# A change to a kernel

A Trainium2 kernel in raw Bass. Each change is traced through the code before it is run; then its result is given, and at the end why.

## The inputs

From the reference program:

~~~python
kernel_name = 'mk_gnn_ffn_d2_gnn_r8_2f459b'
~~~

The reference program's inputs, by name, type and shape:

~~~text
x: float32 [6250, 256]
src: int32 [200000]
dst: int32 [200000]
L0_gnn_W: float32 [256, 256]
L0_gnn_attn_l: float32 [4, 64]
L0_gnn_attn_r: float32 [4, 64]
L0_gnn_bias: float32 [256]
L0_ffn_gate_w: float32 [256, 8]
L0_ffn_gate_b: float32 [8]
L0_ffn_w1: float32 [8, 256, 1024]
L0_ffn_b1: float32 [8, 1024]
L0_ffn_w2: float32 [8, 1024, 256]
L0_ffn_b2: float32 [8, 256]
L1_gnn_W0: float32 [256, 256]
L1_gnn_b0: float32 [256]
L1_gnn_g0: float32 [256]
L1_gnn_bt0: float32 [256]
L1_gnn_W1: float32 [256, 256]
L1_gnn_b1: float32 [256]
L1_gnn_g1: float32 [256]
L1_gnn_bt1: float32 [256]
L1_ffn_Wr: float32 [256, 8]
L1_ffn_br: float32 [8]
L1_ffn_ln_g: float32 [8, 256]
L1_ffn_ln_b: float32 [8, 256]
L1_ffn_W1: float32 [8, 256, 1024]
L1_ffn_b1: float32 [8, 1024]
L1_ffn_W2: float32 [8, 1024, 256]
L1_ffn_b2: float32 [8, 256]
~~~

## The kernel

This version passes the check below. Parts that the changes do not touch are left out, as marked.

~~~python
import math
from contextlib import ExitStack
import numpy as np
import concourse.bass as bass
from concourse import mybir
F32 = mybir.dt.float32
I32 = mybir.dt.int32
BF16 = mybir.dt.bfloat16
F16 = mybir.dt.float16
F32R = mybir.dt.float32r
ALU = mybir.AluOpType
ACT = mybir.ActivationFunctionType
AX_X = mybir.AxisListType.X
RMAX = bass.bass_isa.ReduceOp.max
P = 128
D = 256
# ... lines 17 to 20 left out
TB = 7
# ... lines 22 to 27 left out
EB = 256
NB = math.ceil(E / EB)
NBP = NB + 2
UN = 16
GS = 8
RB = 4
# ... lines 34 to 41 left out
assert UN % GS == 0 and GS % RB == 0 and UN % (2 * NS) == 0
PCH = math.ceil(PAIRS / P)
PCOL = PCH * P
AW = 264
GW = D + HEADS
# ... lines 47 to 87 left out
assert NVB * VB == NBP * EB and NVB <= P
assert KEYS <= 512 and BP % OR == 0 and UW >= PG and UNITS % UR == 0
assert NG * TB == NT
CT = 7
NC = NT // CT
CW = CT * P
assert NC * CT == NT and NC % 2 == 1
def wait(eng, sem, value):
    if isinstance(value, int) and value <= 0:
        return
    eng.wait_ge(sem, value)
# ... lines 99 to 104 left out
        self.eng, self.sem, self.n = eng, sem, 0
# ... lines 106 to 109 left out
def build(nc, x, src, dst, g0_w, g0_al, g0_ar, g0_bias, f0_gw, f0_gb, f0_w1, f0_b1, f0_w2, f0_b2,
# ... lines 111 to 114 left out
    src_cols = nc.dram_tensor("src_cols", [P, PCOL * 2], I32).ap()
    dst_cols = nc.dram_tensor("dst_cols", [P, PCOL * 2], F32).ap()
    near_rows = nc.dram_tensor("near_rows", [PAIRS * EB], F16).ap()
    table0 = nc.dram_tensor("table0", [NT * P, AW], F32).ap()
    counts = nc.dram_tensor("counts", [VT * P, AT], F16).ap()
# ... lines 120 to 125 left out
    with ExitStack() as ctx:
# ... lines 127 to 130 left out
        def sem(name):
            taken.append(nc.alloc_semaphore(name=name))
            return taken[-1]
        def reuse_semaphores():
            nc.clear_and_free_semaphores(taken)
            taken.clear()
# ... lines 137 to 148 left out
        acc = acc_flat.rearrange("p (t d) -> p t d", t=NT)
        acc_x = room(AW)
        src_sb = room(PCOL * 2).bitcast(I32)
        dst_sb = room(PCOL * 2)
        onehot = room(GS * EB).rearrange("p (u j n) -> p u j n", u=GS, j=2)
        got = room(GS * 2 * AW).rearrange("p (u j n) -> p u j n", u=GS, j=2)
        msg = room(RB * 2 * AW).rearrange("p (u j n) -> p u j n", u=RB, j=2)
# ... lines 156 to 172 left out
        assert send_at + 2 * 2 * TB * RW <= ARENA
        zeros_at = (NT + 1) * AW + 4 * PCOL + GS * EB + 2 * GS * AW + 2 * RB * AW + P
        parts = nc.alloc_sbuf_tensor_at("parts", [P, NT * 2 * D], F32R, offset=arena_at).ap()
        ring_at = NT * 2 * D
        a_ring = arena[:, ring_at:ring_at + AT // 2].bitcast(F16).rearrange("p (c n) -> p c n", c=NC)
# ... lines 178 to 185 left out
        iota_n = sb("iota_n", [P, P])
        rings = sb("rings", [P, TB * (D + AW)])
        y_ring = rings[:, 0:TB * D].rearrange("p (t d) -> p t d", t=TB)
        yt_ring = sb("yt_ring", [P, 3, D])
        stage_flat = rings[:, TB * D:]
        stage = stage_flat.rearrange("p (t d) -> p t d", t=TB)
        onehot_t = stage_flat[:, 0:TR * P].bitcast(BF16).rearrange("p (u e) -> p u e", u=TR)
        near_bc = dst_sb[:, 0:NS * EB].bitcast(F16).rearrange("p (s u e) -> p s u e", s=NS, u=2)
        hmid = rings[:, 0:2 * FF].rearrange("p (s c n) -> p s c n", s=2, c=FC)
        x_in = rings[:, 2 * FF:2 * FF + 2 * RW].rearrange("p (s d) -> p s d", s=2)
        y_at = 2 * FF + 2 * RW
        y_out = rings[:, y_at:y_at + 2 * D].rearrange("p (s d) -> p s d", s=2)
        y_near = rings[:, y_at + 2 * D:y_at + 3 * D]
        y_mask = rings[:, y_at + 3 * D:y_at + 4 * D].bitcast(I32)
        y_zero = rings[:, y_at + 4 * D:y_at + 4 * D + 1]
        ticket = rings[:, y_at + 4 * D + 1:y_at + 4 * D + 5].rearrange("p (s n) -> p s n", s=2)
        spare = rings[:, y_at + 4 * D + 5:y_at + 4 * D + 6]
        assert y_at + 4 * D + 6 <= TB * (D + AW)
# ... lines 204 to 209 left out
        assert used[0] <= wgcn_at
        a_wide = sb("a_wide", [P, 2 * CW], F32R)
        centre, total, squares = (rings[:, n * D:(n + 1) * D] for n in range(3))
        own_row = rings[:, 3 * D:5 * D].rearrange("p (u d) -> p u d", u=2)
        square = rings[:, 5 * D:7 * D].rearrange("p (u d) -> p u d", u=2)
# ... lines 215 to 228 left out
        idx_ring = sb("idx_ring", [P, 2 * GS], I32)
# ... lines 230 to 239 left out
        def pair_of(i, u):
            return UN // 2 * i + u // 2 + HALF * (u % 2)
# ... lines 242 to 246 left out
        with nc.Block() as block:
            @block.gpsimd
            def _(pool):
# ... lines 250 to 258 left out
                link(pool.iota(iota_n[:, :], pattern=[[1, P]], base=0, channel_multiplier=0,
# ... lines 260 to 294 left out
        def count_plan():
# ... lines 296 to 299 left out
            block16 = tmp(AT).bitcast(F16).rearrange("p (u a n) -> p u a n", u=2, a=NT)
            lanes16 = tmp(P * LB // 2).bitcast(F16).rearrange("p (n u) -> p n u", u=LB)
            bcols16 = tmp(BCOL // 2).bitcast(F16)
            both = tmp(VT * P // 2)
            kcols16 = both[:, 0:BCOL // 2].bitcast(F16)
# ... lines 305 to 314 left out
            assert at[0] <= NT * AW
            at[0] = (NT + 1) * AW + 4 * PCOL
            onehot_at = at[0]
            onehot16 = onehot.rearrange("p u j n -> p (u j n)").bitcast(BF16).rearrange(
                "p (u j n w) -> p u j n w", u=GS, j=2, w=2)
            tmp(GS * EB + GS * 2 * AW)
            msg_at = at[0]
            oh_b = onehot.rearrange("p u j n -> p (u j n)")[:, 0:OR * P // 2].bitcast(BF16).rearrange(
# ... lines 323 to 332 left out
            assert 2 * BCOL <= AT
# ... lines 334 to 336 left out
            assert max(at[0], gat_at) <= er_at
            ptab = arena[0:1, ARENA - BP:].bitcast(I32)
            assert ARENA - BP >= lists_end
            piota, bad = rings[:, 0:BCOL], rings[:, 0:BCOL]
            blank = rings[:, BCOL:BCOL + KEYS // 2].bitcast(BF16)
            keys16 = rings[:, BCOL + KEYS // 2:BCOL + KEYS // 2 + KB * KEYS // 2].bitcast(F16).rearrange(
                "p (n u) -> p n u", u=KB)
            assert BCOL + (KB + 1) * KEYS // 2 <= TB * (D + AW)
# ... lines 345 to 352 left out
            assert ROWS[-1][2] > 0 and 512 * len(ROWS) >= BCOL
# ... lines 354 to 357 left out
            def count_dve(dve):
# ... lines 359 to 367 left out
                    link(dve.tensor_tensor(later[0:NVB, :, :],
                                           iota_n[0:NVB, :].unsqueeze(1).broadcast_to([NVB, VT, P]),
                                           th_t[0:NVB, :].unsqueeze(2).broadcast_to([NVB, VT, P]), ALU.is_ge))
# ... lines 371 to 403 left out
                    link(dve.tensor_copy(lanes16, iota_n[:, :].unsqueeze(2).broadcast_to([P, P, LB])))
# ... lines 405 to 425 left out
                    pe.wait_ge(v_, mark["last"])
                    for h in range(4):
                        last = pe.matmul(psum[h][:, 0:Q], ones[0:1, :], last_f[:, h * Q:(h + 1) * Q],
                                         start=True, stop=True)
                    last.then_inc(pe_, 1)
                    pe.wait_ge(v_, mark["later"])
                    for t in range(VT):
                        last = pe.matmul(psum[4][:, t:t + 1], later[0:NVB, t, :], ones16[0:NVB, :],
                                         start=True, stop=True)
                    last.then_inc(pe_, 1)
                    pe.wait_ge(v_, mark["ind"])
                    def counted(g):
                        return (ones16 if g else first16)[0:height(g), :]
                    for k in range(BK):
                        for g in range(WG):
                            last = pe.matmul(psum[5][:, k:k + 1], ind[0:height(g), g, k * P:(k + 1) * P], counted(g),
                                             start=(g == 0), stop=(g == WG - 1))
                    last.then_inc(pe_, 1)
                    pe.wait_ge(v_, mark["real"])
                    for b, n, w in ROWS:
                        for g in range(WG):
                            pe.matmul(psum[b][0:1, 0:w], counted(g), ind[0:height(g), g, 512 * n:512 * n + w],
                                      start=(g == 0), stop=(g == WG - 1))
                    for g in range(WG):
                        last = pe.matmul(psum[4 if g < 4 else 7][0:1, (g % 4) * P:(g % 4 + 1) * P], pstart[:, g:g + 1],
                                         ident[:, :], start=True, stop=True)
                    last.then_inc(pe_, 1)
            def count_rows(pool):
                    link = Chain(pool, c_)
                    def count(out, pattern, step):
                        link(pool.iota(out, pattern=pattern, base=0, channel_multiplier=step,
                                       allow_small_or_imprecise_dtypes=True))
                    count(crow, [[1, NVB], [0, VB // CH]], 0)
                    count(pnum, [[0, 1]], 1)
                    count(vlow, [[P, VT]], 0)
                    count(wnum, [[P, WG]], 1)
                    count(wlow, [[WIN * P, WG]], WIN)
                    count(pcol, [[P, BK]], 1)
                    count(piota, [[1, BCOL]], 0)
                    count(kiota, [[1, KEYS]], 0)
            def fetch_pairs(pool):
                    for k in range(BK):
                        for a, table in ((src_i, src_pad), (dst_i, dst_pad)):
                            pool.indirect_dma_start(out=by_pair(a)[:, k, :], out_offset=None,
                                                    in_=table.rearrange("(b e) -> b e", e=CH),
                                                    in_offset=bass.IndirectOffsetOnAxis(ap=cidx[:, k:k + 1], axis=0)
                                                    ).then_inc(g_, 16)
                    pool.wait_ge(g_, 32 * BK)
            def attend():
# ... lines 475 to 482 stand in the diff
                s_ld = {u: sem(f"{tag}_ld{u}") for u in KEPT}
                s_keep = [sem(f"{tag}_keep{r}") for r in range(GS)]
# ... lines 485 to 493 stand in the diff
                mark_at = [(4 + u % 2) * 512 + 511 for u in range(UN)]
                banks_w = [psum[u % 2][:, 0:2 * HEADS].rearrange("p (j h) -> p j h", j=2) for u in range(UN)]
                assert mw < 512
                def cook_dve(dve):
                    link = Chain(dve, v_)
                    link(dve.tensor_copy(rel, dst_i))
                    link(dve.tensor_tensor(by_pair(rel), by_pair(rel),
                                           lowcol.unsqueeze(2).broadcast_to([P, BK, CH]), ALU.subtract))
                    link(dve.tensor_scalar(bf_i, src_i, P - 1, None, ALU.bitwise_and))
                    link(dve.tensor_copy(bf, bf_i))
                    link(dve.tensor_scalar(src_i, src_i, ~127, None, ALU.bitwise_and))
                    link(dve.tensor_copy(srcf, src_i))
                    link(dve.scalar_tensor_tensor(out=srcf, in0=srcf, scalar=WIN / P, in1=rel,
                                                  op0=ALU.mult, op1=ALU.add))
                    link(dve.tensor_scalar(bad, rel, float(WIN), None, ALU.is_ge))
                    link(dve.scalar_tensor_tensor(out=bad, in0=rel, scalar=0.0, in1=bad, op0=ALU.is_lt, op1=ALU.add))
                    link(dve.scalar_tensor_tensor(out=srcf, in0=bad, scalar=8192.0, in1=srcf,
                                                  op0=ALU.mult, op1=ALU.add))
                    mark["pairs"] = link.n
                    link(dve.memset(blank, 0.0))
                    link(dve.tensor_copy(keys16, kiota.unsqueeze(2).broadcast_to([P, KEYS, KB])))
                    mark["cooked"] = link.n
                    dve.tensor_scalar(near16, dst_sb, 16384.0, None, ALU.min).then_inc(s_near, 1)
                    for n in range(2 * BK):
                        k, a = n // 2, n % 2
                        dve.wait_ge(pe_, 1 + n)
                        dve.tensor_scalar((kcols16, bcols16)[a][:, k * P:(k + 1) * P], psum[n % 8][:, 0:P], 16384.0, None,
                                          ALU.min).then_inc(t_, 1)
                def cook_pe(pe):
                    pe.wait_ge(v_, mark["pairs"])
                    for n in range(2 * BK):
                        k, a = n // 2, n % 2
                        if n >= 8:
                            pe.wait_ge(t_, n - 7)
                        pe.transpose(psum[n % 8][:, 0:P], by_pair((srcf, bf)[a])[:, k, :],
                                     ident[:, :]).then_inc(pe_, 1)
                hot, done, copied, zeroed = (sem("fill_" + n) for n in ("hot", "done", "copied", "zeroed"))
                clear = sem("clear")
                stored = [sem(f"fill_stored{u}") for u in range(2)]
                by_bank = psum_all[:, :].rearrange("p (b n) -> p b n", b=8)
                def unit(u):
                    r = u % UR
                    return by_bank[:, UW * r:UW * (r + 1), 0:KEYS]
                def load_many(eng, table, lo, n, low, high, why=None):
                    return nc.values_load_multi_w_load_instructions(
                        table[0:1, lo:lo + n], engines=(eng,), min_val=low, max_val=high,
                        skip_runtime_bounds_check_because=why)[1]
                def fill_dve(dve):
                        dve.wait_ge(t_, 2 * BK)
                        for p in range(BP):
                            if p % LB == 0:
                                if p >= OR:
                                    dve.wait_ge(done, (p - OR + LB) // PG)
                                dve.tensor_tensor(oh_b[:, p // LB % (OR // LB), :, :], lanes16,
                                                  bcols16[:, p:p + LB].unsqueeze(1).broadcast_to([P, P, LB]), ALU.is_equal)
                            if p % KB == 0:
                                last = dve.tensor_tensor(oh_k[:, p // KB % (OR // KB), :, :], keys16,
                                                         kcols16[:, p:p + KB].unsqueeze(1).broadcast_to([P, KEYS, KB]),
# ... lines 552 to 556 left out
                        dve.memset(arena[:, AT:(NT + 1) * AW], 0.0).then_inc(clear, 1)
# ... lines 558 to 578 left out
                def fill_act(act):
# ... lines 580 to 584 left out
                        for u in range(UR):
                            act.wait_ge(t_, 2 * BK)
                            act.copy(unit(u), blank.unsqueeze(1).broadcast_to([P, UW, KEYS])).then_inc(zeroed, 1)
                        for u in range(UNITS):
# ... lines 589 to 594 left out
                            act.copy(block16[:, t % 2, :, j * UW * WIN:(j + 1) * UW * WIN].rearrange(
                                         "p a (b v) -> p b a v", b=UW),
                                     unit(u).rearrange("p b (a v) -> p b a v", v=WIN)).then_inc(copied, 1)
                            if u + UR < UNITS:
                                act.wait_ge(copied, u + 1)
                                act.copy(unit(u), blank.unsqueeze(1).broadcast_to([P, UW, KEYS])).then_inc(zeroed, 1)
# ... lines 601 to 605 left out
                        act.copy(acc_flat[:, 0:AT], blank[:, 0:1].broadcast_to([P, AT])).then_inc(clear, 1)
                def final(i):
                    return isinstance(i, int) and i == STEPS - 1
# ... lines 609 to 616 left out
                        skip_runtime_bounds_check_because="four tile numbers, each a count of at most NT, in six bits each")[1]
                    return lambda u: eng.snap((words[u // 4] // (1 << (6 * (u % 4)))) % 64)
                def fetch(pool, r, pair, landed):
                        for j in range(2):
                            pool.indirect_dma_start(out=got[:, r, j, :], out_offset=None, in_=table0,
                                                    in_offset=bass.IndirectOffsetOnAxis(
                                                        ap=src_sb[:, 2 * pair + j:2 * pair + j + 1], axis=0)
                                                    ).then_inc(landed, 16)
                def fetch_edges(pool):
                        for n in range(NKEPT):
                            turn, r = divmod(n, GS)
                            i, k = divmod(n, len(KEPT))
                            wait(pool, s_st[r], 16 * turn)
                            fetch(pool, r, pair_of(i, KEPT[k]), s_keep[r])
                        for i in range(STEPS):
                            for u in LIVE:
                                if i == 0 and u < GS:
                                    pool.wait_ge(s_st[u], 16 * stores[u])
                                else:
                                    pool.wait_ge(s_m, UN * i + u - GS + 1)
                                fetch(pool, u % GS, pair_of(i, u), s_g[u])
                def keep_sp(sp):
                        for n in range(NKEPT):
                            turn, r = divmod(n, GS)
                            sp.wait_ge(s_keep[r], 32 * (turn + 1))
                            sp.dma_start(edge_rows[n * EB:(n + 1) * EB, :].rearrange("(j p) d -> p j d", p=P),
                                         got[:, r, :, :]).then_inc(s_st[r], 16)
                        for r in range(GS):
                            sp.wait_ge(s_st[r], 16 * stores[r])
                def walk_sp(sp):
                        def load(i, u):
                            wait(sp, s_m, UN * i + u - GS + 1)
                            row = (len(KEPT) * i + KEPT.index(u)) * EB
                            sp.dma_start(got[:, u % GS, :, :], edge_rows[bass.ds(row, EB), :].rearrange(
                                "(j p) d -> p j d", p=P)).then_inc(s_ld[u], 16)
                        def load_row(i, v):
                            wait(sp, s_t, UN * i + 2 * (v - NS) + 2)
                            at_ = (UN // 2 * i + v) * 2 * EB
                            sp.dma_start(near_bc[:, v % NS, :, :].rearrange("p u e -> p (u e)"),
                                         near_rows[bass.ds(at_, 2 * EB)].partition_broadcast(P)).then_inc(s_row[v % NS], 16)
                        sp.wait_ge(s_near, 1)
                        for v in range(2):
                            load_row(0, v)
                        def body(i):
                            for u in range(UN):
                                if u % 2 == 0 and (u + 4 < UN or not final(i)):
                                    v = u // 2 + 2
                                    load_row(i + v // (UN // 2), v % (UN // 2))
                                if u in KEPT:
# ... lines 666 to 676 stand in the diff
                            act.wait_ge(s_z, n + 1)
                            act.activation(z, z, ACT.Relu, scale=-1.0).then_inc(s_low, 1)
                            act.wait_ge(s_low, n + 1)
                            wait(act, s_m, n - 1)
                            act.activation(banks_w[u], z, ACT.Exp, scale=-1.0).then_inc(s_w, 1)
                            wait(act, s_a, n - RB + 1)
                            act.activation(msg[:, u % RB, :, D:GW], z, ACT.Exp, scale=-1.0).then_inc(s_den, 1)
                        def collect(i, u, t):
                            n = UN * i + u
# ... lines 686 to 693 stand in the diff
                        def body(i):
                            tile = tiles_of(act, i * (UN // 4), UN // 4, mybir.EngineType.Activation, tpack_acc)
# ... lines 696 to 710 stand in the diff
                            dve.wait_ge(s_row[v % NS], 16 * (UN // 2 // NS * i + v // NS + 1))
                            wait(dve, s_b, UN * i + u - TR + 1)
                            dve.tensor_scalar(onehot_t[:, u % TR, :], near_bc[:, v % NS, u % 2, :], number[:, 0:1], None,
                                              ALU.is_equal).then_inc(s_t, 1)
                        def score_sum(i, u):
                            zsum = zt[:, u % RB, :, :]
                            dve.wait_ge(s_b, UN * i + u + 1)
                            wait(dve, s_den, UN * i + u - RB + 1)
                            dve.tensor_reduce(zsum, banks_e[u].rearrange("p j k h -> p j h k"), AX_X,
                                              ALU.add).then_inc(s_c, 1)
                        def score_left(i, u):
                            zsum = zt[:, u % RB, :, :]
                            dve.wait_ge(s_c, 2 * (UN * i + u) + 1)
                            if u in KEPT:
                                dve.wait_ge(s_ld[u], 16 * (i + 1))
                            else:
                                dve.wait_ge(s_g[u], 32 * (i + 1))
                            dve.tensor_tensor(zsum, zsum, got[:, u % GS, :, D:AW], ALU.add).then_inc(s_c, 1)
                        def score_max(i, u):
                            dve.wait_ge(s_c, 2 * (UN * i + u) + 2)
                            dve.tensor_tensor(zt[:, u % RB, :, 0:4], zt[:, u % RB, :, 0:4], zt[:, u % RB, :, 4:8],
                                              ALU.max).then_inc(s_z, 1)
                        def messages(i, u):
                            dve.wait_ge(s_w, UN * i + u + 1)
                            wait(dve, s_a, UN * i + u - RB + 1)
                            dve.tensor_tensor(
                                msg[:, u % RB, :, 0:D].rearrange("p j (h d) -> p j h d", h=HEADS),
# ... lines 738 to 745 stand in the diff
                            if u < RB + 1:
                                make_onehot(0, u)
                        for u in range(3):
                            score_sum(0, u)
                            score_left(0, u)
                            score_max(0, u)
                        messages(0, 0)
                        def body(i):
                            for u in range(UN):
                                ahead = (u + 3 < UN or not final(i)) and (i + (u + 3) // UN, (u + 3) % UN)
                                if ahead:
                                    score_sum(*ahead)
                                if u + 1 < UN or not final(i):
                                    messages(i + (u + 1) // UN, (u + 1) % UN)
                                if ahead:
                                    score_left(*ahead)
                                if u + RB + 1 < UN or not final(i):
                                    make_onehot(i + (u + RB + 1) // UN, (u + RB + 1) % UN)
                                if ahead:
                                    score_max(*ahead)
                                if u + TR - 2 < UN or not final(i):
                                    make_turned(i + (u + TR - 2) // UN, (u + TR - 2) % UN)
                        steps(dve, body)
                        dve.wait_ge(s_acc, PAIRS)
                        shared = dve.value_load(tpack[0:1, PAIRS // 4 - 1:PAIRS // 4], min_val=0, max_val=(1 << 24) - 1)
                        cell = arena[:, bass.ds(dve.snap((shared // (1 << 12)) % 64) * AW, mw)]
                        dve.tensor_tensor(cell, cell, acc_x[:, 0:mw], ALU.add)
                def walk_pe(pe):
                        def spread(i, u, t):
                            pe.wait_ge(s_t, UN * i + u + 1)
                            wait(pe, s_z, UN * i + u - 1)
                            for j in range(2):
                                last = pe.matmul(banks_e[u][:, j, :, :].rearrange("p k h -> p (k h)"),
                                                 onehot_t[:, u % TR, j * P:(j + 1) * P],
                                                 arena16[:, bass.ds(t * 24 + parts_at, 24)], start=True, stop=True)
                            last.then_inc(s_b, 1)
                        def add_up(i, u, other):
# ... lines 783 to 789 stand in the diff
                            for j in range(2):
                                last = pe.matmul(banks_a[u][:, 0:mw], onehot[:, u % GS, j, :], msg[:, u % RB, j, 0:mw],
                                                 start=False, stop=False, skip_group_check=True)
                            last.then_inc(s_a, 1)
                        pe.wait_ge(copied, UNITS)
                        pe.wait_ge(s_one, 1)
                        early = pe.value_load(tpack[0:1, 0:1], min_val=0, max_val=(1 << 24) - 1)
                        for u in range(4):
                            spread(0, u, pe.snap((early // (1 << (6 * u))) % 64))
                        def body(i):
                            some = UN // 4 - (1 if final(i) else 0)
                            tile = tiles_of(pe, i * (UN // 4) + 1, some, mybir.EngineType.PE, tpack)
                            flags = pe.value_load(fresh[0:1, bass.ds(i, 1)], min_val=0, max_val=(1 << UN) - 1)
                            for u in range(UN):
                                add_up(i, u, pe.snap((flags // (1 << u)) % 2))
                                if u + 4 < UN or not final(i):
                                    spread(i + (u + 4) // UN, (u + 4) % UN, tile(u))
                        steps(pe, body)
                with nc.Block() as block:
                    @block.vector
                    def _(dve):
                        cook_dve(dve)
                        fill_dve(dve)
                        walk_dve(dve)
                    @block.gpsimd
                    def _(pool):
                        fetch_edges(pool)
                    @block.sync
                    def _(sp):
                        keep_sp(sp)
                        walk_sp(sp)
                    @block.tensor
                    def _(pe):
                        cook_pe(pe)
                        fill_pe(pe)
                        walk_pe(pe)
                    @block.scalar
                    def _(act):
                        fill_act(act)
                        walk_act(act)
            return count_sp, count_rows, count_dve, count_pe, fetch_pairs, attend
        last_i = acc_flat[0:1, 0:NBP].bitcast(I32)
        last_f = acc_flat[0:1, NBP:2 * NBP]
        below = acc_flat[0:P, 2 * NBP:3 * NBP]
        raw = acc_flat[:, 0:2 * PCH * EB].bitcast(I32).rearrange("p (a k e) -> p a k e", a=2, k=PCH)
        cooked = acc_flat[:, 0:2 * PCH * EB].rearrange("p (a k e) -> p a k e", a=2, k=PCH)
        base = 2 * PCH * EB
        assert base >= 3 * NBP
        tlow = acc_flat[:, base:base + 1]
        tnum = acc_flat[:, base + 1:base + 2]
        pstart = acc_flat[:, base + 2:base + 3]
        piota = acc_flat[:, base + 8:base + 8 + PCOL]
        trow = acc_flat[0:1, base + 8:base + 8 + PCOL]
        ind = acc_flat[:, base + 8 + PCOL:base + 8 + 2 * PCOL]
        trow2 = acc_flat[0:1, base + 8 + PCOL:base + 8 + PCOL + PAIRS + 4]
        b2 = base + 8 + 2 * PCOL
# ... lines 846 to 852 left out
        assert b2 + 64 + PAIRS // 4 + PAIRS <= AT + P * LB // 2
        near_st = ind.bitcast(F16).rearrange("p (k e) -> p k e", k=PCH)
# ... lines 855 to 862 left out
        with nc.Block() as block:
# ... lines 864 to 885 left out
            def _(pool):
# ... lines 887 to 891 left out
                link(pool.iota(piota, pattern=[[1, PCOL]], base=0, channel_multiplier=0,
# ... lines 893 to 904 left out
            def _(dve):
# ... lines 906 to 924 left out
                for h in range(2):
                    link(dve.tensor_copy(trow[:, h * (PCOL // 2):(h + 1) * (PCOL // 2)],
                                         psum[3 + h][0:1, 0:PCOL // 2]))
# ... lines 928 to 957 left out
                assert half == STEPS
# ... lines 959 to 976 left out
            def _(pe):
# ... lines 978 to 986 left out
                for h in range(2):
                    last = pe.matmul(psum[3 + h][0:1, 0:PCOL // 2], tile_one[0:NT, 0:1],
                                     ind[0:NT, h * (PCOL // 2):(h + 1) * (PCOL // 2)], start=True, stop=True)
# ... lines 990 to 1032 left out
        def project(tag, width, w_sb, rows_of, evac, load, n_load, before=None, n_before=0, store=None, gather=None):
            s = {n: sem(tag + "_" + n) for n in ("w", "y", "t", "yt", "f", "e", "b", "q", "h", "n")}
            s["out"] = [sem(f"{tag}_out{u}") for u in range(TB)]
            with nc.Block() as block:
# ... lines 1037 to 1059 left out
                def _(act):
# ... lines 1061 to 1064 left out
                    def transposed(i, u):
# ... lines 1066 to 1068 left out
                        act.copy(yt_ring[:, TURN[u], :], psum[TURN[u]][:, 0:D]).then_inc(s["yt"], 1)
# ... lines 1070 to 1146 left out
        def dense_walk(tag, bias, g, bt, wipe):
            a_in, o_pe, o_v, o_r, o_c, o_acc, o_blank, o_wiped, o_k, o_d, o_s, o_sq, o_first, o_mean, o_clear = (
                sem(tag + "_" + n) for n in ("bias", "pe", "v", "r", "c", "acc", "blank", "wiped",
                                             "k", "d", "s", "sq", "first", "mean", "clear"))
            wipe_to = expert_flat.rearrange("(p i j c) -> p i j c", p=P, i=VT // 2, j=4)
            s_a = [sem(f"{tag}_a{c}") for c in range(NC)]
            o_cv, o_used, o_h = (sem(tag + "_" + n) for n in ("cv", "used", "h"))
# ... lines 1154 to 1157 left out
            assert 4 * P + ZCOL <= TB * AW
# ... lines 1159 to 1164 left out
            with nc.Block() as block:
                @block.sync
                def _(sp):
# ... lines 1168 to 1170 left out
                    def body(i):
                        for u in range(2):
                            t = 2 * i + u
                            for c in range(NC):
                                wait(sp, o_cv, NC * (t - 1) + c + 1)
                                sp.dma_start(a_ring[:, c, :],
                                             counts[bass.ds(t * P, P), c * CW:(c + 1) * CW]).then_inc(s_a[c], 16)
                        if wipe:
                            wait(sp, o_blank, 1)
                            sp.dma_start(wipe_to[:, bass.ds(i, 1), :, :].rearrange("p i j c -> p (i j) c"),
                                         blank.unsqueeze(1).broadcast_to([P, 4, ZCOL])).then_inc(o_wiped, 16)
# ... lines 1182 to 1217 left out
                def _(act):
                    def widen(t, u, c):
                        act.wait_ge(s_a[c], 16 * t + 16)
                        wait(act, o_used, NC * t + c - 1)
                        w = (u + c) % 2
                        act.copy(a_wide[:, w * CW:(w + 1) * CW], a_ring[:, c, :]).then_inc(o_cv, 1)
                    def upper_sum(t, u):
                        act.wait_ge(o_used, NC * t + NC)
                        wait(act, o_v, t)
                        act.copy(upper, psum[u][:, 0:D]).then_inc(o_h, 1)
# ... lines 1228 to 1231 left out
                    def body(i):
                        for u in range(2):
                            t = 2 * i + u
                            early = isinstance(t, int)
                            for c in range(NC):
                                widen(t, u, c)
# ... lines 1238 to 1245 left out
                def _(dve):
                    flat = real_of[:, :, :].rearrange("p k t -> p (k t)")
                    def choose(r, u):
                        wait(dve, o_r, r - 1)
                        dve.tensor_scalar(pick[:, u, 0, :], iota_n[:, :], flat[:, bass.ds(r, 1)], None, ALU.is_equal)
                        dve.tensor_scalar(pick[:, u, 1, :], iota_n[:, :], flat[:, bass.ds(r + VT + 1, 1)], None,
# ... lines 1252 to 1304 left out
        def own_peaks():
# ... lines 1306 to 1308 left out
            hot, low = onehot[:, 0, :, :], onehot[:, 1, :, :]
# ... lines 1310 to 1313 left out
            with nc.Block() as block:
# ... lines 1315 to 1330 left out
                def _(dve):
                    def pair(n, own_, t):
# ... lines 1333 to 1338 left out
                        link(dve.tensor_tensor(hot, iota_n[:, :].unsqueeze(1).broadcast_to([P, 2, P]),
                                               dst_sb[:, bass.ds(2 * own_, 2)].unsqueeze(2).broadcast_to([P, 2, P]),
                                               ALU.is_equal))
                        link(dve.tensor_scalar(low, hot, FMAX, -FMAX, ALU.mult, ALU.add))
                        dve.wait_ge(f_g, 32 * n + 32)
                        for j in range(2):
                            for h in range(HEADS):
                                link(dve.scalar_tensor_tensor(
                                    out=masked[:, j, h, :], in0=hot[:, j, :],
                                    scalar=got[:, 0, j, D + h:D + h + 1], in1=low[:, j, :],
# ... lines 1349 to 1357 left out
                    with dve.If(is_wide(dve)):
# ... lines 1359 to 1361 left out
                        with dve.Fori(0, STEPS) as i:
                            for w in range(UN // 4):
                                word = dve.value_load(tpack[0:1, bass.ds(UN // 4 * i + w, 1)],
                                                      min_val=0, max_val=(1 << 24) - 1)
                                for u in range(4):
                                    pair(UN * i + 4 * w + u, pair_of(i, 4 * w + u),
# ... lines 1368 to 1392 left out
        def gat_out_act(act, s, i, u):
# ... lines 1394 to 1396 left out
            act.copy(er_flat[:, bass.ds(k * 8, HEADS)], psum[3 + TURN[u]][:, GW:AW])
            act.copy(stage[:, u, 0:GW], psum[3 + TURN[u]][:, 0:GW]).then_inc(s["e"], 1)
# ... lines 1399 to 1418 left out
        with nc.Block() as block:
# ... lines 1420 to 1425 left out
            def _(dve):
# ... lines 1427 to 1435 left out
                link(dve.tensor_copy(peak, small[:, 8:12].unsqueeze(1).broadcast_to([P, NT, HEADS])))
        own_peaks()
        b_v = sem("b_v")
        with nc.Block() as block:
            @block.vector
            def _(dve):
                link = Chain(dve, b_v)
                er, low = er_u[:, :, 0:4], er_u[:, :, 4:8]
# ... lines 1444 to 1446 left out
                link(dve.scalar_tensor_tensor(out=low, in0=er, scalar=0.2, in1=peak, op0=ALU.mult, op1=ALU.subtract))
# ... lines 1448 to 1455 left out
        class Attended:
# ... lines 1457 to 1465 left out
            def vector_start(self, dve):
                link = Chain(dve, self.set)
                den = acc[:, :, D:GW]
                link(dve.tensor_scalar(den, den, 1e-30, None, ALU.max))
                link(dve.reciprocal(den, den))
                link(dve.tensor_scalar(lnt[:, 3, :], acc[:, :, GW], 1.0, None, ALU.add))
# ... lines 1472 to 1476 left out
            def vector_first(self, dve, g):
                lo, hi = g * TB, (g + 1) * TB
                a, xs = acc[:, lo:hi, 0:D], xres[:, lo:hi, :]
                ah = a.rearrange("p t (h d) -> p t h d", h=HEADS)
                dve.tensor_tensor(ah, ah, acc[:, lo:hi, D:GW].unsqueeze(3).broadcast_to([P, TB, HEADS, HD]),
                                  ALU.mult).then_inc(self.bias, 1)
                dve.wait_ge(self.bias, 2 * g + 1)
                dve.tensor_tensor(a, a, self.bias_row.unsqueeze(1).broadcast_to([P, TB, D]),
# ... lines 1485 to 1502 left out
            def scalar(self, act, g):
# ... lines 1504 to 1507 left out
                act.activation(half, acc[:, g * TB:(g + 1) * TB, 0:D], ACT.Relu, scale=-1.0).then_inc(self.exp, 1)
                act.wait_ge(self.exp, 2 * g + 1)
                act.activation(half, half, ACT.Exp, scale=-1.0).then_inc(self.exp, 1)
        class Normed:
# ... lines 1512 to 1522 left out
            def vector_first(self, dve, g):
                a = xres[:, g * TB:(g + 1) * TB, :]
                dve.tensor_tensor(a, a, scaled_g.unsqueeze(1).broadcast_to([P, TB, D]), ALU.mult).then_inc(self.mul, 1)
                dve.wait_ge(self.mul, 2 * g + 1)
                dve.tensor_tensor(a, a, scaled_b.unsqueeze(1).broadcast_to([P, TB, D]), ALU.add).then_inc(self.mul, 1)
# ... lines 1528 to 1538 left out
        def serve(tag, choices, cap, region, gate, gate_bias, w2, make):
            s_w, s_w2, s_keep, s_y, s_t, s_yt, s_f, s_v, s_a, s_hit, s_pre, s_row, s_slot, s_bn, s_var, s_root, s_ln = (
                sem(tag + "_" + n) for n in ("w", "w2", "keep", "y", "t", "yt", "f", "v", "a", "hit", "pre", "row",
                                             "slot", "bn", "var", "root", "ln"))
# ... lines 1543 to 1555 left out
            oh = [grid() for _ in range(choices)]
# ... lines 1557 to 1563 left out
            assert at[0] <= TB * AW
            scale2, shift2 = lnt[:, 3, :], lnt[:, 4, :]
            def over_e(a):
                return a.unsqueeze(2).broadcast_to([P, TB, NE])
            def over_t(a):
                return a.unsqueeze(1).broadcast_to([P, TB, NE])
# ... lines 1570 to 1575 left out
            with nc.Block() as block:
                @block.sync
                def _(sp):
                    sp.dma_start(gate_w[:, :, :], gate.rearrange("(c k) n -> k c n", c=KC)).then_inc(s_w, 16)
                    sp.dma_start(gate_b[:, :], gate_bias.partition_broadcast(P)).then_inc(s_w, 16)
# ... lines 1581 to 1597 left out
                def _(act):
                    def gate_in(t):
# ... lines 1600 to 1603 left out
                        else:
                            wait(act, s_t, t - TB + 1)
# ... lines 1606 to 1616 left out
                    def turned(t):
                        act.wait_ge(s_t, t + 1)
                        wait(act, s_f, t - 2)
                        act.copy(yt_ring[:, t % 3, :], psum[t % 3][:, 0:D]).then_inc(s_yt, 1)
# ... lines 1621 to 1629 left out
                    for g in range(NG):
                        lo = g * TB
                        for u in range(TB):
# ... lines 1633 to 1635 left out
                            if u == 2 and g:
                                act.wait_ge(s_hit, 2 * g - 1)
                                act.activation(probs, probs, ACT.Exp).then_inc(s_a, 1)
# ... lines 1639 to 1647 left out
                    act.activation(probs, probs, ACT.Exp).then_inc(s_a, 1)
                @block.tensor
                def _(pe):
                    pe.wait_ge(s_w, 32)
                    def turn(t):
# ... lines 1653 to 1657 left out
                        last.then_inc(s_t, 1)
# ... lines 1659 to 1666 left out
                    def counted(g):
# ... lines 1668 to 1670 left out
                        pe.matmul(into[:, 1:TB + 1, :], all16[:, :], chosen[:, 0:1, :].broadcast_to([P, TB, NE]),
                                  start=True, stop=False)
                        pe.matmul(into[:, 1:TB, :], tri16[:, :], chosen[:, 1:TB, :], start=False, stop=False)
                        for v in range(1, TB):
                            last = pe.matmul(into[:, v + 1:TB + 1, :], all16[:, :],
                                             chosen[:, v:v + 1, :].broadcast_to([P, TB - v, NE]),
# ... lines 1677 to 1687 left out
                def _(dve):
# ... lines 1689 to 1731 left out
                    def choose(g):
                        dve.wait_ge(s_a, g + 1)
# ... lines 1734 to 1736 left out
                        for k in range(choices):
# ... lines 1738 to 1741 left out
                            link(dve.tensor_tensor(oh[k], over_t(iota_m), over_e(red), ALU.is_equal))
                            if k + 1 < choices:
                                link(dve.scalar_tensor_tensor(out=probs, in0=oh[k], scalar=-4.0, in1=probs,
                                                              op0=ALU.mult, op1=ALU.add))
                            if g == NG - 1:
                                link(dve.tensor_tensor(oh[k], oh[k], over_e(valid[:, NT - TB:NT]), ALU.mult))
                        if choices == 1:
                            dve.tensor_copy(chosen, oh[0]).then_inc(s_hit, 1)
                        else:
                            dve.tensor_tensor(chosen, oh[0], oh[1], ALU.add).then_inc(s_hit, 1)
                    def slots(g):
# ... lines 1753 to 1762 left out
                        for k in range(choices):
# ... lines 1764 to 1766 left out
                            if cap:
                                link(dve.tensor_tensor(oh[k], oh[k], within, ALU.mult))
                            if cap or g == NG - 1:
                                link(dve.reduce_sum(m, oh[k], AX_X))
                            link(dve.tensor_tensor(t0, oh[k], place, ALU.mult))
# ... lines 1772 to 1815 left out
                    link(dve.tensor_tensor(reach, iota_n[0:1, :].unsqueeze(1).broadcast_to([1, NE - 1, P]),
                                           start[0:1, 1:NE].unsqueeze(2).broadcast_to([1, NE - 1, P]), ALU.is_ge))
                    link(dve.reduce_sum(te, reach.rearrange("p e n -> p n e"), AX_X))
                    link(dve.tensor_copy(tile_e[:, :], te))
                    link(dve.tensor_tensor(reach, reach, gap[0:1, 0:NE - 1].unsqueeze(2).broadcast_to([1, NE - 1, P]),
                                           ALU.mult))
                    link(dve.reduce_sum(te, reach.rearrange("p e n -> p n e"), AX_X))
                    link(dve.tensor_tensor(te, te, iota_n[0:1, :], ALU.add))
# ... lines 1824 to 1840 left out
        def experts(tag, tiles, w1, b1, b2, func, affine):
            s_w, s_b, s_bt, s_t, s_x, s_h, s_hm, s_y, s_yo, s_go, s_p, s_c, s_k = (
                sem(tag + "_" + n) for n in ("w", "b", "bt", "t", "x", "h", "hm", "y", "yo", "go", "p", "c", "k"))
# ... lines 1844 to 1861 left out
            with nc.Block() as block:
                @block.sync
                def _(sp):
                    sp.dma_start(raw[0:NE * FC, 0:P], b1.rearrange("e (c k) -> (e c) k", k=P)).then_inc(s_b, 16)
                    if affine:
                        for a, v in enumerate(affine):
                            sp.dma_start(raw[0:NE * KC, P * (a + 1):P * (a + 2)],
                                         v.rearrange("e (c k) -> (e c) k", k=P)).then_inc(s_b, 16)
                    sp.dma_start(b2_bc, b2.rearrange("e d -> (e d)").partition_broadcast(P)).then_inc(s_w, 16)
# ... lines 1871 to 1906 left out
                def _(dve):
                    dve.wait_ge(s_w, 16)
# ... lines 1909 to 1915 left out
                    def rows_in(k, u):
                        dve.wait_ge(s_t, k + 1)
# ... lines 1918 to 1929 left out
                    def keep(k, u):
                        wait(dve, s_c, links * (k - 1))
                        dve.wait_ge(s_in[u], 8 * (k - u) + 16)
                        dve.tensor_copy(ticket[:, u, :], x_in[:, u, D:RW]).then_inc(s_p, 1)
                    def rows_out(k, u):
                        at = [0]
                        def link(ins):
                            ins.then_inc(s_c, 1)
                            at[0] += 1
                            dve.wait_ge(s_c, links * k + at[0])
# ... lines 1940 to 1950 left out
                        if clean:
                            link(dve.tensor_tensor(y_mask, y, y, ALU.not_equal))
                            dve.sem_inc(s_k, 1)
                            link(dve.copy_predicated(y, y_mask, y_zero.broadcast_to([P, D])))
# ... lines 1955 to 1958 left out
                        assert at[0] == links
# ... lines 1960 to 1993 left out
                def _(pe):
                    pe.wait_ge(s_b, 16 * n_raw)
# ... lines 1996 to 2001 left out
                    pe.wait_ge(s_w, 16)
                    def turn(k, u):
# ... lines 2004 to 2007 left out
                        last.then_inc(s_t, 1)
# ... lines 2009 to 2063 left out
        def batch_stats(tag, apart):
            s_m, s_v, s_sq = (sem(tag + "_" + n) for n in ("m", "v", "sq"))
            to_g, to_b = (scaled_g, scaled_b) if apart else (bn_g, bn_b)
            mu, var = stage[:, 0, 0:D], stage[:, 1, 0:D]
            with nc.Block() as block:
                @block.vector
                def _(dve):
                    link = Chain(dve, s_v)
                    dve.wait_ge(s_m, 1)
# ... lines 2073 to 2087 left out
                def _(pe):
                    pe.matmul(psum[0][:, 0:D], ones[:, :], total, start=True, stop=True)
                    pe.matmul(psum[1][:, 0:D], ones[:, :], squares, start=True, stop=True).then_inc(s_m, 1)
# ... lines 2091 to 2132 left out
~~~

## The check

Each version is built for the chip and then run in the instruction-level simulator with its race detector on. The run must end, and the outputs must be finite and agree with the reference within bounds. A version can fail by a data race, a semaphore race, a deadlock, NaN or inf, wrong values, a read of memory that it has not written, or a refusal by the build. The simulator fills memory that was never written with NaN and refuses most reads of bytes that still belong to an earlier tile.

## Change 1, to the kernel above

~~~diff
--- before.py
+++ after.py
@@ -475,8 +475,8 @@
                 v_, pe_, t_ = (sem("cook_" + n) for n in ("v", "pe", "t"))
                 mark = {}
                 tag, gw, mw = "gat_walk", AW, MW
-                s_oh, s_t, s_b, s_z, s_w, s_den, s_m, s_a, s_acc, s_c, s_one, s_low, s_up, s_near, s_lanes = (
-                    sem(tag + "_" + n) for n in ("oh", "t", "b", "z", "w", "den", "m", "a", "acc", "c", "one", "low", "up",
+                s_oh, s_t, s_b, s_z, s_w, s_den, s_m, s_a, s_acc, s_c, s_one, s_low, s_near, s_lanes = (
+                    sem(tag + "_" + n) for n in ("oh", "t", "b", "z", "w", "den", "m", "a", "acc", "c", "one", "low",
                                                  "near", "lanes"))
                 s_row = [sem(f"{tag}_row{r}") for r in range(NS)]
                 s_g = {u: sem(f"{tag}_g{u}") for u in LIVE}
@@ -485,9 +485,7 @@
                 s_st = [sem(f"{tag}_st{r}") for r in range(GS)]
                 stores = [len(range(r, NKEPT, GS)) for r in range(GS)]
                 near16 = rings[:, 0:PCOL].bitcast(F16)
-                pair_lanes = rings[:, PCOL:PCOL + P].bitcast(F16).rearrange("p (n j) -> p n j", j=2)
-                hot16 = rings[:, PCOL + P:PCOL + P + RB * P].bitcast(BF16).rearrange("p (r n j) -> p r n j", r=RB, j=2)
-                assert PCOL + P + RB * P <= TB * D
+                lanes_two = rings[:, PCOL:PCOL + P].bitcast(F16).rearrange("p (j n) -> p j n", j=2)
                 zt = small[:, :].rearrange("p (u j h) -> p u j h", u=RB, j=2)
                 banks_e = [psum[2 + u % 2][:, 0:48].rearrange("p (j k h) -> p j k h", j=2, k=3) for u in range(UN)]
                 banks_a = [psum[4 + 2 * (u % 2)] for u in range(UN)]
@@ -666,11 +664,6 @@
                                     load(i, u)
                         steps(sp, body)
                 def walk_act(act):
-                        def widen(i, u):
-                            n = UN * i + u
-                            act.wait_ge(s_oh, n + 1)
-                            wait(act, s_a, n - GS + 1)
-                            act.copy(onehot[:, u % GS, :, :], hot16[:, u % RB, :, :].rearrange("p n j -> p j n")).then_inc(s_up, 1)
                         def weights(i, u):
                             n = UN * i + u
                             z = zt[:, u % RB, :, 0:4]
@@ -686,8 +679,6 @@
                             act.wait_ge(s_a, n + 1)
                             wait(act, s_acc, n)
                             act.copy(arena[:, bass.ds(t * AW, mw)], banks_a[u][:, 0:mw]).then_inc(s_acc, 1)
-                        for u in range(RB):
-                            widen(0, u)
                         for u in range(2):
                             weights(0, u)
                         act.wait_ge(clear, 2)
@@ -696,15 +687,13 @@
                             for u in range(UN):
                                 if u + 2 < UN or not final(i):
                                     weights(i + (u + 2) // UN, (u + 2) % UN)
-                                if u + RB < UN or not final(i):
-                                    widen(i + (u + RB) // UN, (u + RB) % UN)
                                 collect(i, u, tile(u))
                         steps(act, body)
                 def walk_dve(dve):
                         def make_onehot(i, u):
-                            wait(dve, s_up, UN * i + u - RB + 1)
-                            dve.tensor_tensor(hot16[:, u % RB, :, :], pair_lanes,
-                                              near16[:, bass.ds(2 * pair_of(i, u), 2)].unsqueeze(1).broadcast_to([P, P, 2]),
+                            wait(dve, s_a, UN * i + u - GS + 1)
+                            dve.tensor_tensor(onehot[:, u % GS, :, :], lanes_two,
+                                              near16[:, bass.ds(2 * pair_of(i, u), 2)].unsqueeze(2).broadcast_to([P, 2, P]),
                                               ALU.is_equal).then_inc(s_oh, 1)
                         def make_turned(i, u):
                             v = u // 2
@@ -738,8 +727,9 @@
                                 got[:, u % GS, :, 0:D].rearrange("p j (h d) -> p j h d", h=HEADS),
                                 banks_w[u].unsqueeze(3).broadcast_to([P, 2, HEADS, HD]),
                                 ALU.mult).then_inc(s_m, 1)
+                        dve.wait_ge(clear, 2)
                         dve.memset(msg[:, :, :, GW:AW], 1.0).then_inc(s_one, 1)
-                        dve.tensor_copy(pair_lanes, iota_n[:, :].unsqueeze(2).broadcast_to([P, P, 2])).then_inc(s_lanes, 1)
+                        dve.tensor_copy(lanes_two, iota_n[:, :].unsqueeze(1).broadcast_to([P, 2, P])).then_inc(s_lanes, 1)
                         dve.wait_ge(s_lanes, 1)
                         for u in range(TR - 2):
                             make_turned(0, u)
@@ -783,7 +773,7 @@
                             n = UN * i + u
                             pe.wait_ge(s_m, n + 1)
                             pe.wait_ge(s_den, n + 1)
-                            pe.wait_ge(s_up, n + 1)
+                            pe.wait_ge(s_oh, n + 1)
                             wait(pe, s_acc, n - 1)
                             pe.matmul(psum_all[:, bass.ds(other * 512 + mark_at[u], 1)], ident16[:, :], ident16[:, 0:1],
                                       start=True, stop=True, skip_group_check=True)
~~~

### Trace

1. The hunks, in order.
 - Semaphores: `s_up` and its name "up" are dropped.
 - Buffers: `pair_lanes` [P, n, j] becomes `lanes_two` [P, j, n] at the same `rings[:, PCOL:PCOL + P]`. `hot16` and its assert go.
 - `walk_act`: `widen` is deleted, along with its prologue of RB calls and its call in `body`.
 - `make_onehot`: it writes `onehot[:, u % GS, :, :]` directly and waits on `s_a` at n-GS+1 instead of on `s_up`.
 - DVE prologue: `dve.wait_ge(clear, 2)` is added, and the lanes copy changes its broadcast axis.
 - `add_up`: the wait on `s_up` becomes a wait on `s_oh`.

2. Semaphore unpacking. The targets are s_oh, s_t, s_b, s_z, s_w, s_den, s_m, s_a, s_acc, s_c, s_one, s_low, s_near and s_lanes, which is 14. The strings are oh, t, b, z, w, den, m, a, acc, c, one, low, near and lanes, also 14 and in the same order. The printed uses of `s_up` were in `widen`, `make_onehot` and `add_up`, and all three are edited. Uses of `hot16` and `pair_lanes` were in `widen`, `make_onehot` and the DVE prologue's lanes copy, also edited. No printed line keeps an old name.

3. Shapes of the new comparison. `lanes_two` is P float words read as F16, so 256 elements, arranged as [P, 2, 128]. The copy reads `iota_n.unsqueeze(1).broadcast_to([P, 2, P])`, the same shape, so `lanes_two[p, j, n]` = n. `near16[:, ds(2*pair, 2)]` is [P, 2], and `unsqueeze(2).broadcast_to([P, 2, P])` gives the value of edge half j along n. The output `onehot[:, slot, :, :]` is [P, 2, 128], since EB = 256 with j=2. So `onehot[p, j, n]` = (near[p, j] == n). The old path computed [p, n, j] and permuted it to "p j n", which is the same content. Lane numbers up to 127 are exact in F16, and the 16384 clamp never equals a lane. Values agree.

4. Operand legality. `tensor_tensor` has two SBUF F16 inputs, both starting at partition 0, and an SBUF output of the arena's 4-byte type. The VectorE page of the Trainium skill warns of hangs when two SBUF inputs start in different quadrants; here both start in quadrant 0. `own_peaks` builds `hot`, a view of `onehot`, with a DVE `tensor_tensor` under `ALU.is_equal` as well, so the output type is acceptable to that instruction.

5. Is a slot overwritten while PE still reads it? Slot u % 8 for index n was last read by `add_up` of n-8, whose last matmul does `last.then_inc(s_a, 1)`. After that `s_a` is at least n-7. `make_onehot` waits for n-GS+1 = n-7. For n = 8 it waits 1, so matmul 0 is finished. For n = 21 (slot 5) it waits 14, so matmul 13 is finished. UN is a multiple of GS, so slots continue across trips. Matmuls complete in program order, so the count names the right one. The write-after-read holds.

6. Does PE read before the write? `add_up` of n waits `s_oh` >= n+1. `s_oh` is raised once per `make_onehot`, in order n = 0, 1, 2, and so on, by the DVE instruction itself. Value n+1 therefore means index n was written. No other engine's increments are mixed in: `s_oh` is DVE only and `s_a` is PE only.

7. Can the new `s_a` wait close a cycle? At DVE trip n, `make_onehot` handles n+5 and waits `s_a` >= n-2, that is, `add_up` of n-3.
 - Earlier in the same trip, `messages(n+1)` already waits `s_a` at n+1-RB+1 = n-2, the same value. The new wait adds no constraint there.
 - `add_up` of n-3 needs `s_m` n-2 and `s_oh` n-2, both issued in earlier trips. It also needs `s_den` n-2 and `s_acc` n-4 from ACT.
 - ACT reaches `collect(n-4)` after `weights(n-2)`, which needs the score chain of n-2, finished in trip n-5.
 - At trip 5 the wait is 3, met by `add_up` of 2, whose message was made at trip 1. On the last trips the guards `u + RB + 1 < UN` skip the call.
No loop.

8. Negative wait values. If `i` is a register on trip 0, `make_onehot(i, 5)` gives -2 at run time, where the helper only skips ints. In that same body, `messages(i, 1)` waits `s_a` at UN*i + 1 - 3 = UN*i - 2, the identical expression. The definition of `steps` is left out, but whatever trip forms it produces, this value is already met in them. The later half `i + 1` gives positive values.

9. The early write to `onehot` is the main question. During the fill, `oh_b` lies in `onehot`, and PE reads it. Formerly ACT's `widen` wrote there only after `fill_act`. Now DVE writes it. The new line `dve.wait_ge(clear, 2)` stands before the msg memset and before any `make_onehot`. `clear` receives one increment from DVE's memset of `arena[:, AT:...]` and one from ACT's last `act.copy(acc_flat[:, 0:AT], ...)`. Value 2 needs both. ACT's increment follows all its unit copies, each of which reads PE's finished bank. The exact waits are in lines 589 to 594 and 601 to 605, left out. ACT's own copy of a bank has to follow PE's matmuls into it, so the read of `oh_b` is past. The old writer was placed by that same program point, and the DVE write is now after it by a semaphore.

10. Can waiting for `clear` hang? DVE's own increment is issued in `fill_dve`, ahead of this wait. ACT's is issued in `fill_act`, ahead of `walk_act`. `fill_act` shows waits on `t_` and `copied`, fed by the cook and ACT itself. PE's `fill_pe` precedes `walk_pe`, where `s_one` and `s_t` are first needed. SP and Pool do not need DVE's walk for `keep_sp`. ACT's later `weights` needs DVE, but comes after its increment. The printed lines show no cycle. ACT also still waits `clear` 2; two waits of one monotone count are not a semaphore race.

11. `rings` overlap. `lanes_two` occupies the words of the former `pair_lanes`. `blank` and `keys16` also live in `rings` and are read in the fill by ACT and DVE. The wait on `clear` now precedes the lanes copy, so ACT's last read of `blank` is done. `dve.wait_ge(s_lanes, 1)` orders the copy before its reader. `near16` is written by the cook; `load_row` overwrites only `dst_sb`, after `s_near`. Nothing printed writes `near16` in the walk.

12. Removed waits. `widen` waited `s_a` n-GS+1, now carried by `make_onehot`. Its reuse guard for `hot16` goes with that buffer. ACT loses instructions only, and no other wait depended on them.

13. Weighing. No fault was found. The riskiest new access is DVE's first write of `onehot` slots 0 to 4 against the fill's PE reads of `oh_b`, closed by `dve.wait_ge(clear, 2)`. The remaining doubt is in the unseen fill lines. The forecast is a pass.

Verdict before the run: it passes the check (chance of passing: 88 in 100).

### Result

The version passed the check. It also gave the right result on a Trainium2 chip.

## Why change 1 passed

A near version failed with a data race:

~~~text
RaceCondition: Single-core race (core 0)
WRITE(rings) without proper synchronization with prior op READ(rings) which is Activation instruction #599, but this WRITE is only synchronized with Activation instructions through #597.
Prior Instruction I-38237 : ACT TensorCopy wait:S[fill_stored1]>=400 out=[dt.float32@arena_set:[[30720, 128], [1, 6272]]] in=[dt.bfloat16@rings_set+4864:[[7280, 128], [0, 6272]]]  update:S[clear]++1
[cut]
~~~

From that version to this one:

~~~diff
--- before.py
+++ after.py
@@ -728,4 +728,5 @@
                                 banks_w[u].unsqueeze(3).broadcast_to([P, 2, HEADS, HD]),
                                 ALU.mult).then_inc(s_m, 1)
+                        dve.wait_ge(clear, 2)
                         dve.memset(msg[:, :, :, GW:AW], 1.0).then_inc(s_one, 1)
                         dve.tensor_copy(lanes_two, iota_n[:, :].unsqueeze(1).broadcast_to([P, 2, P])).then_inc(s_lanes, 1)
~~~

The easiest place to break is `rings`. ACT's fill reads `blank`, a slice of `rings`, up to its last `act.copy(acc_flat[:, 0:AT], blank[:, 0:1].broadcast_to([P, AT])).then_inc(clear, 1)`, while DVE's walk prologue writes `rings` through `lanes_two` and, via `make_turned`, through `onehot_t`.

Before the change the order came indirectly. `make_onehot(0, 4)` waited for `s_up` >= 1, raised by ACT's `widen(0, 0)`, which is issued after `fill_act` on ACT's strict FIFO. Deleting `widen` removed that edge. The replacement `s_a` waits are negative or zero for the first slots, so `wait` skips them.

The near version's message names exactly that ACT read, whose update is `S[clear]++1`, against an unnamed write of `rings` ordered only through Activation #597, not #599. The writer is likely `make_turned(0, 5)`. If the offset 4864 counts bf16 elements, `blank` starts at word 2432; `onehot_t` starts at word TB*D = 1792 with 128 words a slot, so word 2432 is the start of slot 5. That call follows `make_onehot(0, 4)`.

`dve.wait_ge(clear, 2)` needs ACT's increment, so all those writes follow the read. The rule, that a write and another engine's access to the same bytes need a semaphore path, fits the message and the Trainium skill's architecture page.

The trace in hindsight. The forecast was right. Step 11 decided it, closing ACT's last read of `blank` with the wait on `clear`; it checked only the lanes copy, not `onehot_t`. Step 13 ranked the `oh_b` reads as riskiest, while the near run reported `rings`.

Step 12 is false: "no other wait depended on them". `make_onehot(0, 4)` waited `s_up` >= 1, which held DVE's later `rings` writes behind `fill_act`.

Step 7 asks for more than `add_up` of n-3 needs: `s_acc` >= n-4 is already met by `collect(n-5)`, after `weights(n-3)`, while the step follows `collect(n-4)`. Its order is right and its conclusion, no loop, stands.

Steps 9 and 10 leaned on left-out fill lines; the pass settles them for the simulator, and the chip run gave the right result.

To carry over. When a stage on another engine is deleted, list what its semaphore ordered indirectly, including later writes to shared scratch by the waiting engine, and check that an explicit wait replaces that edge where the new waits start at zero or below.
